# Expert phase: seven early tiles, two PSUM banks for the expert output, bias weighted before the product arrives, direct row offsets, and an earlier second-last output product

A Trainium2 kernel in raw Bass, reviewed for correctness before it was run.

## The reference

~~~python
import numpy as np
import jax
import jax.numpy as jnp
def _softmax(x, axis=-1):
    return jax.nn.softmax(x, axis=axis)
def _gelu(x):
    return jax.nn.gelu(x, approximate=True)
def _silu(x):
    return jax.nn.silu(x)
def _sigmoid(x):
    return jax.nn.sigmoid(x)
def _layernorm(x, axis=-1, eps=1e-05):
    m = jnp.mean(x, axis=axis, keepdims=True)
    v = jnp.var(x, axis=axis, keepdims=True)
    return (x - m) / jnp.sqrt(v + eps)
def _scatter_add(tgt, idx, src, axis=0):
    return tgt.at[idx].add(src)
def _segment_sum(src, seg, n):
    return jax.ops.segment_sum(src, seg, n)
kernel_name = 'mk_conv_attn_hybrid_d2_conv_nhwc768_r4_7c8586'
def setup_inputs(seed: int=0):
    np.random.seed(seed)
    _w = jnp.asarray
    def _rec_inputs():
        import jax
        import jax.numpy as jnp
        _gk = jax.random.key(seed)
        x = -4.65e-05 + 0.9999 * jax.random.normal(jax.random.fold_in(_gk, 1), (16, 16, 16, 192), jnp.float32)
        return x
    x = _rec_inputs()
    def _L0_conv_setup():
        import jax, jax.numpy as jnp
        import numpy as np
        P = 3
        def dct_basis(n, dtype):
            k = jnp.arange(n, dtype=dtype)[:, None]
            i = jnp.arange(n, dtype=dtype)[None, :]
            C = jnp.cos(jnp.pi / n * (i + 0.5) * k)
            scale = jnp.where(k == 0, 1.0 / np.sqrt(n), np.sqrt(2.0 / n)).astype(dtype)
            return C * scale
        key = jax.random.key(seed)
        kf, kw = jax.random.split(key)
        B, H, W, D = (16, 16, 16, 192)
        f = jax.random.normal(kf, (B, H, W, D), dtype=jnp.float32)
        W1 = jax.random.normal(kw, (D, D), dtype=jnp.float32) * 0.02
        b1 = jnp.zeros((D,), dtype=jnp.float32)
        return {'f': f, 'W1': W1, 'b1': b1}
    _L0_conv_all = _L0_conv_setup()
    _L0_conv_in = {k: v for k, v in _L0_conv_all.items() if k in ('W1', 'b1')}
    del _L0_conv_all
    def _L1_attn_setup():
        import jax, jax.numpy as jnp
        import numpy as np
        EPS = 1e-05
        def _layernorm(x, w, b):
            mu = jnp.mean(x, axis=-1, keepdims=True)
            var = jnp.mean(jnp.square(x - mu), axis=-1, keepdims=True)
            return (x - mu) * jax.lax.rsqrt(var + EPS) * w + b
        key = jax.random.key(seed)
        ks = jax.random.split(key, 8)
        B, S, D = (4, 512, 192)
        H = int(2.0 * D)
        QK = 32
        s = lambda fan_in: 1.0 / np.sqrt(fan_in)
        return {'x': jax.random.normal(ks[0], (B, S, D), dtype=jnp.float32), 'ln_w': jnp.ones((D,), jnp.float32), 'ln_b': jnp.zeros((D,), jnp.float32), 'W_hidden': jax.random.normal(ks[1], (H * 2, D), jnp.float32) * s(D), 'b_hidden': jnp.zeros((H * 2,), jnp.float32), 'W_qk': jax.random.normal(ks[2], (QK, D), jnp.float32) * s(D), 'b_qk': jnp.zeros((QK,), jnp.float32), 'gamma': jax.random.normal(ks[3], (2, QK), jnp.float32) * 0.02, 'beta': jnp.zeros((2, QK), jnp.float32), 'W_out': jax.random.normal(ks[4], (D, H), jnp.float32) * s(H), 'b_out': jnp.zeros((D,), jnp.float32)}
    _L1_attn_all = _L1_attn_setup()
    _L1_attn_in = {k: v for k, v in _L1_attn_all.items() if k in ('ln_w', 'ln_b', 'W_hidden', 'b_hidden', 'W_qk', 'b_qk', 'gamma', 'beta', 'W_out', 'b_out')}
    del _L1_attn_all
    def _L1_ffn_setup():
        import jax, jax.numpy as jnp
        import numpy as np
        B, S, H, F, E, TOP_K = (4, 512, 192, 768, 8, 2)
        key = jax.random.key(seed)
        ks = jax.random.split(key, 6)
        x = jax.random.normal(ks[0], (B, S, H), dtype=jnp.float32)
        Wr = jax.random.normal(ks[1], (E, H), dtype=jnp.float32) * 0.02
        Wi = jax.random.normal(ks[2], (E, F, H), dtype=jnp.float32) * 0.02
        bi = jnp.zeros((E, F), dtype=jnp.float32)
        Wo = jax.random.normal(ks[3], (E, H, F), dtype=jnp.float32) * 0.02
        bo = jnp.zeros((E, H), dtype=jnp.float32)
        return {'x': x, 'Wr': Wr, 'Wi': Wi, 'bi': bi, 'Wo': Wo, 'bo': bo}
    _L1_ffn_all = _L1_ffn_setup()
    _L1_ffn_in = {k: v for k, v in _L1_ffn_all.items() if k in ('Wr', 'Wi', 'bi', 'Wo', 'bo')}
    del _L1_ffn_all
    return {'x': x, 'L0_conv_W1': _L0_conv_in['W1'], 'L0_conv_b1': _L0_conv_in['b1'], 'L1_attn_ln_w': _L1_attn_in['ln_w'], 'L1_attn_ln_b': _L1_attn_in['ln_b'], 'L1_attn_W_hidden': _L1_attn_in['W_hidden'], 'L1_attn_b_hidden': _L1_attn_in['b_hidden'], 'L1_attn_W_qk': _L1_attn_in['W_qk'], 'L1_attn_b_qk': _L1_attn_in['b_qk'], 'L1_attn_gamma': _L1_attn_in['gamma'], 'L1_attn_beta': _L1_attn_in['beta'], 'L1_attn_W_out': _L1_attn_in['W_out'], 'L1_attn_b_out': _L1_attn_in['b_out'], 'L1_ffn_Wr': _L1_ffn_in['Wr'], 'L1_ffn_Wi': _L1_ffn_in['Wi'], 'L1_ffn_bi': _L1_ffn_in['bi'], 'L1_ffn_Wo': _L1_ffn_in['Wo'], 'L1_ffn_bo': _L1_ffn_in['bo']}
def reference(x, L0_conv_W1, L0_conv_b1, L1_attn_ln_w, L1_attn_ln_b, L1_attn_W_hidden, L1_attn_b_hidden, L1_attn_W_qk, L1_attn_b_qk, L1_attn_gamma, L1_attn_beta, L1_attn_W_out, L1_attn_b_out, L1_ffn_Wr, L1_ffn_Wi, L1_ffn_bi, L1_ffn_Wo, L1_ffn_bo):
    import jax
    import jax.numpy as jnp
    def _L0_conv_ref(f, W1, b1):
        import jax, jax.numpy as jnp
        import numpy as np
        P = 3
        def dct_basis(n, dtype):
            k = jnp.arange(n, dtype=dtype)[:, None]
            i = jnp.arange(n, dtype=dtype)[None, :]
            C = jnp.cos(jnp.pi / n * (i + 0.5) * k)
            scale = jnp.where(k == 0, 1.0 / np.sqrt(n), np.sqrt(2.0 / n)).astype(dtype)
            return C * scale
        B, H, W, D = f.shape
        Hp = (H + P - 1) // P * P
        Wp = (W + P - 1) // P * P
        if Hp != H or Wp != W:
            f = jnp.pad(f, ((0, 0), (0, Hp - H), (0, Wp - W), (0, 0)), mode='edge')
        C = dct_basis(P, f.dtype)
        x = f.reshape(B, Hp // P, P, Wp // P, P, D).transpose(0, 1, 3, 2, 4, 5)
        x = jnp.einsum('ap,bhwpqd->bhwaqd', C, x)
        x = jnp.einsum('bhwaqd,cq->bhwacd', x, C)
        x = jax.nn.gelu(jnp.einsum('...i,oi->...o', x, W1) + b1, approximate=False)
        x = jnp.einsum('pa,bhwpqd->bhwaqd', C, x)
        x = jnp.einsum('bhwaqd,qc->bhwacd', x, C)
        out = x.transpose(0, 1, 3, 2, 4, 5).reshape(B, Hp, Wp, D)
        return out[:, :H, :W, :]
    def _L1_attn_ref(x, ln_w, ln_b, W_hidden, b_hidden, W_qk, b_qk, gamma, beta, W_out, b_out):
        import jax, jax.numpy as jnp
        import numpy as np
        EPS = 1e-05
        def _layernorm(x, w, b):
            mu = jnp.mean(x, axis=-1, keepdims=True)
            var = jnp.mean(jnp.square(x - mu), axis=-1, keepdims=True)
            return (x - mu) * jax.lax.rsqrt(var + EPS) * w + b
        seq_len = x.shape[-2]
        normed = _layernorm(x, ln_w, ln_b)
        hg = jax.nn.silu(jnp.einsum('bsd,hd->bsh', normed, W_hidden) + b_hidden)
        v, gate = jnp.split(hg, 2, axis=-1)
        Z = jax.nn.silu(jnp.einsum('bsd,qd->bsq', normed, W_qk) + b_qk)
        q = Z * gamma[0] + beta[0]
        k = Z * gamma[1] + beta[1]
        sim = jnp.einsum('bid,bjd->bij', q, k) / seq_len
        A = jnp.square(jax.nn.relu(sim))
        V = jnp.einsum('bij,bjd->bid', A, v) * gate
        out = jnp.einsum('bih,dh->bid', V, W_out) + b_out
        return out + x
    def _L1_ffn_ref(x, Wr, Wi, bi, Wo, bo):
        import jax, jax.numpy as jnp
        import numpy as np
        B, S, H, F, E, TOP_K = (4, 512, 192, 768, 8, 2)
        xf = x.reshape(-1, x.shape[-1])
        router_logits = jnp.einsum('th,eh->te', xf, Wr)
        topk_vals, topk_idx = jax.lax.top_k(router_logits, TOP_K)
        routing_weights = jax.nn.softmax(topk_vals, axis=-1)
        h = jnp.einsum('th,efh->etf', xf, Wi) + bi[:, None, :]
        h = jax.nn.gelu(h, approximate=False)
        expert_out = jnp.einsum('etf,ehf->eth', h, Wo) + bo[:, None, :]
        expert_out = jnp.transpose(expert_out, (1, 0, 2))
        gathered = jnp.take_along_axis(expert_out, topk_idx[:, :, None], axis=1)
        out = jnp.einsum('tk,tkh->th', routing_weights, gathered)
        return out.reshape(x.shape)
    def _gn(v, G=32, eps=1e-05):
        B_, H_, W_, C_ = v.shape
        g = v.reshape(B_, H_, W_, G, C_ // G)
        m = jnp.mean(g, axis=(1, 2, 4), keepdims=True)
        s = jnp.var(g, axis=(1, 2, 4), keepdims=True)
        return ((g - m) / jnp.sqrt(s + eps)).reshape(v.shape)
    def _ln_c(v, eps=1e-06):
        m = jnp.mean(v, axis=-1, keepdims=True)
        s = jnp.var(v, axis=-1, keepdims=True)
        return (v - m) / jnp.sqrt(s + eps)
    def _ln_t(v, eps=1e-05):
        m = jnp.mean(v, axis=-1, keepdims=True)
        s = jnp.var(v, axis=-1, keepdims=True)
        return (v - m) / jnp.sqrt(s + eps)
    def _to_tokens(v):
        B_, H_, W_, C_ = v.shape
        return v.reshape(B_, H_ * W_, C_)
    def _from_tokens(t, like):
        return t.reshape(like.shape)
    x = x + _L0_conv_ref(_gn(x), L0_conv_W1, L0_conv_b1)
    t = _to_tokens(x)
    t = t + _L1_attn_ref(_ln_t(t), L1_attn_ln_w, L1_attn_ln_b, L1_attn_W_hidden, L1_attn_b_hidden, L1_attn_W_qk, L1_attn_b_qk, L1_attn_gamma, L1_attn_beta, L1_attn_W_out, L1_attn_b_out)
    t = t + _L1_ffn_ref(_ln_t(t), L1_ffn_Wr, L1_ffn_Wi, L1_ffn_bi, L1_ffn_Wo, L1_ffn_bo)
    x = _from_tokens(t, x)
    return x
_drawn_inputs = setup_inputs
def setup_inputs(seed=0):
    import zlib
    import numpy as np
    out = dict(_drawn_inputs(seed))
    spreads = {'L0_conv_b1': (0.0, 0.1),
     'L1_attn_ln_w': (1.0, 0.6),
     'L1_attn_ln_b': (0.0, 0.8),
     'L1_attn_b_hidden': (0.0, 0.8),
     'L1_attn_b_qk': (0.0, 0.8),
     'L1_attn_beta': (0.0, 0.8),
     'L1_attn_b_out': (0.0, 2.0),
     'L1_ffn_bi': (0.0, 2.0),
     'L1_ffn_bo': (0.0, 2.0)}
    factors = {'L1_attn_W_hidden': 8.0,
     'L1_attn_W_qk': 8.0,
     'L1_attn_gamma': 8.0,
     'L1_attn_W_out': 8.0,
     'L1_ffn_Wr': 28.674,
     'L1_ffn_Wi': 37.293,
     'L1_ffn_Wo': 24.685}
    for name, (base, spread) in spreads.items():
        noise = np.random.default_rng([zlib.crc32(name.encode()), seed]).standard_normal(out[name].shape)
        drawn = base * np.exp(spread * noise) if base else spread * noise
        out[name] = jnp.asarray(drawn.astype(out[name].dtype))
    for name, factor in factors.items():
        out[name] = (out[name] * factor).astype(out[name].dtype)
    return out
~~~

## The kernel before

This version passed the check below.

Parts that the change does not touch are left out, as marked.

~~~python
from contextlib import ExitStack
import numpy as np
import concourse.bass as bass
from concourse import mybir
IMAGES, SIDE, D = 16, 16, 192
TOKENS = IMAGES * SIDE * SIDE
SEQ = SIDE * SIDE
P = 128
HALVES = SEQ // P
GROUPS = 32
GC = D // GROUPS
BLOCK = 3
BROWS = -(-SIDE // BLOCK)
FCH = 2 * BROWS * BLOCK * BLOCK
NFC = BROWS // 2
KC = 96
NKC = D // KC
HID = 2 * D
QK = 32
EXPERTS, FF = 8, 768
FCHUNKS = FF // P
KA = P
KB = D - P
BIAS_HI, BIAS_LO = KB, 96
KBB = BIAS_LO + 1
VR = HID + EXPERTS
SLICE = VR + HID
OUT_W = D + EXPERTS
assert 2 * KB == P and BIAS_LO > BIAS_HI
REGION = TOKENS + P
SPARE = EXPERTS * REGION
ID, WEIGHT, DATA = 0, 1, 2
ROW = DATA + D
WIDE = D + KB
ROWS_P = TOKENS // P
TWO = 2 * P
HALF_TILES = (2 * TOKENS + EXPERTS * (P - 1)) // P
PAIRS = (HALF_TILES - EXPERTS) // 2
SINGLES = HALF_TILES - 2 * PAIRS
MOE_TILES = PAIRS + SINGLES
assert TWO == SEQ and PAIRS % 2 == 1 and SINGLES >= EXPERTS
MAX_PAIRS = TOKENS // TWO
FIRST_TILES = 5
FIRST_IMAGES = IMAGES - 4
assert FIRST_TILES % 2 == 1 and FIRST_TILES < PAIRS
assert 2 * FIRST_IMAGES * SEQ - EXPERTS * (TWO - 1) > FIRST_TILES * TWO
LN_EPS = 1e-5
SCALED = IMAGES - 4
X_GROUPS = (1, 1, 2, 4, 8)
assert sum(X_GROUPS) == IMAGES
_WIDTHS = [("ident", P), ("ones", P), ("before", P), ("fwd0", 2 * FCH), ("fwd1", 2 * FCH),
           ("inv0a", P), ("inv0b", P), ("inv1b", P), ("inv1c", P), ("expert_no", EXPERTS),
# ... lines 53 to 55 left out
CONST_AT, CONST_W = {}, 0
# ... lines 57 to 109 left out
class Chain:
# ... lines 111 to 117 left out
    def link(self, ins):
        self.mark(ins)
        self.wait()
def pipeline(eng, step, first, last, ahead, behind, unroll=1, parity=False, chain=None, per=0, upto=None, skip=0):
    assert not parity or unroll == 2
    def run(i, odd):
# ... lines 124 to 141 left out
def build(nc, x, consts, w1, b1, ln_w, ln_b, w_hid, w_qk, b_hid, b_qk, b_i, gamma, beta, w_out, w_out_t, b_out, b_col, w_r,
          w_i, w_o, b_o, out):
    f32, f32r, i32, bf16 = mybir.dt.float32, mybir.dt.float32r, mybir.dt.int32, mybir.dt.bfloat16
    ALU, ACT, AX = mybir.AluOpType, mybir.ActivationFunctionType, mybir.AxisListType
    ds = bass.ds
    lists = nc.dram_tensor("lists", (SPARE + TWO, ROW), f32, kind="Internal").ap()
    ctx = ExitStack()
    with ctx:
        def sb(name, shape, dt=f32):
            return ctx.enter_context(nc.sbuf_tensor(name, shape, dt))
        def sem(name):
            return ctx.enter_context(nc.semaphore(name))
# ... lines 154 to 158 left out
        X = sb("X", [P, IMAGES * HALVES, D])
# ... lines 160 to 257 left out
        LATE = 3
# ... lines 259 to 273 left out
        b_o_sb = sb("b_o_sb", [P, EXPERTS, D])
        slot_rows = conv_only[:, 0:4 * slot_width].rearrange("p (b t c) -> p b t c", b=2, t=2)
        meta = sb("meta", [P, MOE_TILES, 2, 2], i32)
        later_parts = (nA_hi, nA_lo, nB)
        second_parts = (w_hi[:, 0, 0:TWO], w_hi[:, 0, TWO:2 * TWO], w_hi[:, 1, 0:TWO])
        y_at = CONST_AT["fwd0"][0]
        assert y_at + 4 * D <= CONST_AT["inv1c"][1]
        y_sb = const[:, y_at:y_at + 4 * D].rearrange("p (b t c) -> p b t c", b=2, t=2)
        y_row = sb("y_row", [P, 2, 2], i32)
        y_id = sb("y_id", [P, 2, 2], i32)
        no_offset = sb("no_offset", [P, 2], i32)
        ps = ctx.enter_context(nc.psum_tensor("ps", [P, 8, 512], f32))
        ps_coef = ps[0:KC, 0:2, 0:NFC * FCH]
        ps_mix = ps[:, 2:4, :].rearrange("p b (k c) -> p (b k) c", c=256)[0:FCH, 0:NFC, 0:D]
        ps_conv = ps[:, 4, 0:HALVES * D].rearrange("p (t c) -> p t c", c=D)
        ps_gsum, ps_gsq = ps[:, 5, 0:GROUPS], ps[:, 6, 0:GROUPS]
        ps_nT = ps[:, 0, :].rearrange("p (k n) -> p k n", k=2)
        ps_z = ps[0:QK, 1, 0:SEQ]
        ps_sim = ps[:, 1, :].rearrange("p (t n) -> p t n", t=HALVES)
        ps_v = ps[:, 2:4, 0:HID]
# ... lines 294 to 299 left out
        ps_table = [ps[0:1, 7, 0:2 * P], ps[0:1, 4, 0:2 * P], ps[0:1, 5, 0:2 * P]]
        prep_at = np.cumsum([0, HID, QK, 2 * EXPERTS, HID // P * EXPERTS]).tolist()
        ps_b_hid, ps_b_qk = ps[0:KBB, 7, 0:HID], ps[0:KBB, 7, prep_at[1]:prep_at[2]]
        ps_sums = ps[:, 7, prep_at[2]:prep_at[3]].rearrange("p (n e) -> p n e", n=2)
        ps_out_r = ps[:, 7, prep_at[3]:prep_at[4]].rearrange("p (c e) -> p c e", e=EXPERTS)
        ps_h = ps[:, 0:FCHUNKS // 2, :].rearrange("p b (c n) -> p b c n", c=2)
        def ps_sT(j):
            bank = {0: 0, 1: 5}.get(j, 3) if isinstance(j, int) else 3
            return ps[:, bank, :].rearrange("p (k n) -> p k n", k=2)
        ps_y = ps[:, 7, 0:2 * D].rearrange("p (t c) -> p t c", c=D)
        ld_const, ld_rest, ld_w1, ld_attn, ld_exp = (sem(f"ld_{n}") for n in ("const", "rest", "w1", "attn", "exp"))
        ld_x = [sem(f"ld_x{n}") for n in range(len(X_GROUPS))]
        ld_hid, ld_prep, wide_done, prep_ps, prep_done = (
            sem(n) for n in ("ld_hid", "ld_prep", "wide_done", "prep_ps", "prep_done"))
        ld_wi, id_done = sem("ld_wi"), [sem(f"id_done_{n}") for n in ("even", "odd")]
        we_hi_done, we_done = sem("we_hi_done"), sem("we_done")
        hi_done, parts_done = sem("hi_done"), sem("parts_done")
        nT_hi_done, nB_bias_done = sem("nT_hi_done"), sem("nB_bias_done")
        bf_set = sem("bf_set")
        ones_set = sem("ones_set")
        dve_self, pool_self = sem("dve_self"), sem("pool_self")
        gsum_in, gsum_done = sem("gsum_in"), sem("gsum_done")
        xc_done, sq_done = sem("xc_done"), sem("sq_done")
        gsq_in, gsq_done, grs_done, xn_done = sem("gsq_in"), sem("gsq_done"), sem("grs_done"), sem("xn_done")
# ... lines 324 to 354 left out
        CONV = dict(first=-4, last=IMAGES, ahead=4, behind=1, unroll=2, parity=True)
        ATTN = dict(first=-1, last=IMAGES, ahead=4, behind=1, unroll=2)
        MOE = dict(first=1, last=MOE_TILES, ahead=1, behind=1, unroll=2, parity=True, upto=PAIRS)
# ... lines 358 to 371 left out
        def tiles(i):
            return ds(i * HALVES, HALVES)
        def grouped(ap):
            return ap.rearrange("p t (g c) -> p t g c", c=GC)
        def over_channels(ap):
            return ap.unsqueeze(1).unsqueeze(3).broadcast_to((P, HALVES, GROUPS, GC))
        def pad_lists(eng, experts, done):
            eng.wait_ge(ends_done, 1)
            for e in experts:
                at = eng.value_load(list_end[0:1, e:e + 1], min_val=e * REGION, max_val=e * REGION + TOKENS)
                eng.dma_start(lists[ds(at, P), :], pad_rows[:, :]).then_inc(done, 16)
        @block.sync
        def _(sp):
            split = CONST_AT["ones"][1]
            sp.dma_start(const[:, 0:split], consts[:, 0:split]).then_inc(ld_const, 16)
            first = 0
            for n, (group, images) in enumerate(zip(ld_x, X_GROUPS)):
                here = slice(first * HALVES, (first + images) * HALVES)
                sp.dma_start(X[:, here, :], x[:, here, :]).then_inc(group, 16)
                first += images
                if n == 1:
# ... lines 393 to 407 left out
            sp.dma_start(b_out_sb[:, :], b_out.partition_broadcast(P)).then_inc(ld_attn, 16)
            sp.dma_start(b_o_sb[:, :, :], b_o.partition_broadcast(P)).then_inc(ld_attn, 16)
            for e in range(EXPERTS - LATE):
                sp.dma_start(we_all[:, e, :], w_i[:, e, :]).then_inc(ld_wi, 16)
            for e in range(EXPERTS):
                sp.dma_start(w_o_sb[:, e, :, :], w_o[:, e, :, :]).then_inc(ld_exp, 16)
            sp.wait_ge(pads_ready, 1)
            sp.dma_start(out[TOKENS:TOKENS + P, :], pad_rows[:, DATA:ROW]).then_inc(stored, 16)
            for n in range(2):
                sp.dma_start(lists[SPARE + n * P:SPARE + (n + 1) * P, :], pad_rows[:, :]).then_inc(padded, 16)
            ov = out[0:TOKENS, :].rearrange("(p n) c -> p n c", p=P)
            def store(i):
                wait_alone(sp, t2_done, i + 1, ld_const)
                sp.dma_start(ov[:, tiles(i), :], X[:, tiles(i), :]).then_inc(stored, 16)
            sp.wait_ge(prep_done, 2)
            for e in range(EXPERTS - LATE, EXPERTS):
                sp.dma_start(we_all[:, e, :], w_i[:, e, :]).then_inc(ld_wi, 16)
            with sp.Fori(0, IMAGES - 2) as i:
                store(i)
            def load_tile(j, odd):
                at = sp.value_load(tile_row[0:1, ds(j, 1)], min_val=0, max_val=SPARE)
                n = rows_of(j)
                sp.dma_start(slot_rows[:, odd, 0:n, 0:ROW],
                             lists[ds(at, n * P), :].rearrange("(p t) c -> p t c", t=n)).then_inc(rows_in[odd], 16)
            sp.wait_ge(tiles_done, 2)
            sp.wait_ge(scattered, 16 * 2 * HALVES * FIRST_IMAGES)
            for j in range(2):
                load_tile(j, j)
            store(IMAGES - 2)
            def load_next(j, odd):
                wait_alone(sp, sT_ps, j - 1, ld_const)
                sp.wait_ge(meta_done, j - 1)
                load_tile(j, odd)
            for j in range(2, FIRST_TILES):
                if j == FIRST_TILES - 1:
                    store(IMAGES - 1)
                load_next(j, j % 2)
            pad_lists(sp, range(EXPERTS // 2), padded)
            sp.wait_ge(tiles_done, 6)
            sp.wait_ge(padded, 16 * (EXPERTS // 2 + 2))
            sp.wait_ge(padded_late, 16 * (EXPERTS // 2))
            sp.wait_ge(scattered, 16 * 2 * HALVES * IMAGES)
            load_next(FIRST_TILES, FIRST_TILES % 2)
            with sp.Fori(FIRST_TILES + 1, PAIRS - 1, 2) as j:
                for odd in range(2):
                    load_next(j + odd, odd)
            for j in range(PAIRS - 1, MOE_TILES):
                load_next(j, j % 2)
        @block.gpsimd
        def _(pool):
# ... lines 458 to 465 left out
            chain.link(pool.memset(ln_b_wide, 0.0))
            pool.wait_ge(ld_const, 16)
            def widen():
                pool.wait_ge(ld_hid, 16 * 4)
                pool.wait_ge(ld_prep, 16 * 6)
                for row in (BIAS_HI, BIAS_LO):
                    pool.tensor_copy(ln_b_wide[:, :, row:row + 1], ln_sb[:, 1, :].unsqueeze(2))
                for k in range(NKC):
                    last = pool.tensor_scalar(b_wide[:, k, :], K("ones", KC), b_col_sb[:, k:k + 1], None, ALU.mult)
                last.then_inc(wide_done, 1)
            def set_up_lists():
                chain.link(pool.memset(pad_rows[:, :], 0.0))
                chain.link(pool.memset(no_offset[:, :], 0))
                chain.link(pool.memset(minus_half[:, :], -0.5))
                chain.link(pool.memset(next_ids[:, :], HALVES))
                pool.wait_ge(ld_rest, 16)
                chain.link(pool.tensor_copy(pad_rows[:, ID:ID + 1].bitcast(i32), K("pad_id")))
                pool.tensor_copy(list_at[:, :], K("list_base")).then_inc(pads_ready, 1)
                for rows in (row_a, row_b):
                    chain.link(pool.tensor_copy(rows[:, :, ID:ID + 1].bitcast(i32), K("ids").unsqueeze(2)))
                chain.link(pool.tensor_copy(before_bf[:, :], K("before")))
                pool.tensor_copy(ones_bf[:, :], K("ones")).then_inc(bf_set, 1)
                pool.wait_ge(bf_set, 1)
            def conv_step(i, odd):
                if isinstance(i, int) and i == IMAGES - 2:
                    set_up_lists()
                if not absent(i + 3):
                    wait(pool, xn_done, i + 2)
                    wait(pool, sq_done, i + 2)
                    wait_alone(pool, gmean_done, i + 4, ld_const)
                    pool.tensor_tensor(grouped(xc[:, 1 - odd, :, :]), grouped(X[:, tiles(i + 3), :]),
                                       over_channels(gmean[:, :]), ALU.subtract).then_inc(xc_done, 1)
                if isinstance(i, int) and i == 0:
                    widen()
                if not absent(i + 2):
                    wait_alone(pool, grs_done, i + 3, ld_const)
                    wait(pool, coef_ps, i + 2)
                    pool.tensor_tensor(grouped(xn[:, :, :]), grouped(xc[:, odd, :, :]),
                                       over_channels(grs[:, :]), ALU.mult).then_inc(xn_done, 1)
            pipeline(pool, conv_step, **CONV)
            def attn_step(i):
                r = i - 1
                if not absent(r):
                    wait_alone(pool, u_var_done, r + 1, ld_const)
                    wait(pool, u_done, r)
                    pool.tensor_tensor(u_pow[:, :], u_var[:, :], minus_half[:, :], ALU.pow).then_inc(u_pow_done, 1)
                if not absent(i):
                    whole = X[:, tiles(i), :]
                    wait_alone(pool, sum_done, i + 1, ld_const)
                    pool.tensor_tensor(whole, whole, b_out_sb[:, :].unsqueeze(1).broadcast_to((P, HALVES, D)),
                                       ALU.add).then_inc(base_done, 1)
                if not absent(r):
                    wait(pool, scattered, r * (16 * 2 * HALVES))
                    for rows, ids_done in ((row_a, ids_a_done), (row_b, ids_b_done)):
                        ids = rows[:, :, ID:ID + 1].bitcast(i32)
                        pool.tensor_tensor(ids, ids, next_ids[:, :].unsqueeze(2), ALU.add).then_inc(ids_done, 1)
                    wait_alone(pool, row_a_done, r + 1, ld_const)
                    pool.tensor_copy(row_b[:, :, DATA:ROW], row_a[:, :, DATA:ROW]).then_inc(row_b_done, 1)
                    wait_alone(pool, ids_a_done, r + 1, ld_const)
                    pool.wait_ge(ids_b_done, r + 1)
                    pool.wait_ge(row_b_done, r + 1)
# ... lines 527 to 530 left out
                            pool.indirect_dma_start(
                                out=lists, out_offset=bass.IndirectOffsetOnAxis(ap=slots[:, c, t:t + 1], axis=0),
                                in_=rows[:, t, :], in_offset=None).then_inc(scattered, 16)
            pool.wait_ge(ld_attn, 16 * 5)
            pipeline(pool, attn_step, **ATTN)
            pad_lists(pool, range(EXPERTS // 2, EXPERTS), padded_late)
            pool.wait_ge(stored, 16 * (IMAGES + 1))
            def add_rows(j, odd, nth):
                n = rows_of(j)
                pool.wait_ge(y_done[odd], nth)
                wait(pool, added, added_before(j))
                pool.tensor_tensor(y_id[:, odd, 0:n], y_row[:, odd, 0:n], no_offset[:, 0:n],
                                   ALU.add).then_inc(id_done[odd], 1)
                wait_alone(pool, id_done[odd], nth, ld_const)
                for t in range(n):
                    pool.indirect_dma_start(
                        out=out, out_offset=bass.IndirectOffsetOnAxis(ap=y_id[:, odd, t:t + 1], axis=0),
                        in_=y_sb[:, odd, t, :], in_offset=None, compute_op=ALU.add).then_inc(added, 16)
            for j in range(2):
                add_rows(j, j, 1)
            with pool.Fori(2, PAIRS // 2 + 1) as nth:
                for odd in range(2):
                    add_rows((nth - 1) * 2 + odd, odd, nth)
            for j in range(PAIRS - 1, MOE_TILES):
                add_rows(j, j % 2, j // 2 + 1)
        @block.scalar
        def _(act):
# ... lines 558 to 608 left out
            pipeline(act, conv_step, **CONV)
            def base_of(i):
                wait_alone(act, normed_done, i + 1, ld_const)
                for t in range(HALVES):
                    at = ds(i * HALVES + t, 1)
                    last = act.activation(X[:, at, :], X[:, at, :], ACT.Identity, bias=r_bias[:, at],
                                          scale=r_scale[:, at])
                last.then_inc(sum_done, 1)
            def weights_high(j, odd):
                if isinstance(j, int) and j == FIRST_TILES:
                    act.wait_ge(tiles_done, 6)
                e = act.value_load(tile_expert[0:1, ds(j, 1)], min_val=0, max_val=EXPERTS - 1)
                wait(act, h_ps, (j - 1) * (FCHUNKS // 2))
                for k in range(2):
                    here = slice(k * FF, (k + 1) * FF)
                    act.activation(we_hi[:, odd, here].unsqueeze(1), we_all[:, ds(e, 1), here],
                                   ACT.Copy).then_inc(we_hi_done, 1)
            def rows_high(j):
                n = rows_of(j) * P
# ... lines 628 to 641 left out
            def attn_step(i):
# ... lines 643 to 676 left out
                if not absent(r):
                    wait(act, scattered, r * (16 * 2 * HALVES))
                    act.wait_ge(diff_done, r + 1)
                    act.activation(tanh_d[:, :], diff[:, :], ACT.Tanh, scale=0.5).then_inc(tanh_done, 1)
                    wait_alone(act, u_done, r + 1, ld_const)
                    for t in range(HALVES):
                        at = ds(r * HALVES + t, 1)
# ... lines 684 to 686 left out
                if last_image(i + 1):
                    act.wait_ge(ld_wi, 16 * EXPERTS)
                    act.wait_ge(tiles_done, 2)
                    weights_high(0, 0)
            pipeline(act, attn_step, **ATTN)
            def moe_step(j, odd):
                if not absent(j + 1, MOE_TILES):
                    weights_high(j + 1, 1 - odd)
# ... lines 695 to 698 left out
            pipeline(act, moe_step, **dict(MOE, first=2), skip=4)
            act.wait_ge(added, added_before(MOE_TILES))
            act.wait_ge(stored, 16 * (IMAGES + 1))
        @block.vector
        def _(dve):
            chain = Chain(dve, dve_self)
            INV_GROUP = 1.0 / (SEQ * GC)
# ... lines 706 to 749 left out
            def low_parts(i):
                wait_alone(dve, nT_hi_done, i + 1, ld_const)
                dve.tensor_tensor(nA_lo[:, :], ps_nT[:, 0, :], nA_hi.bitcast(f32), ALU.subtract)
                dve.tensor_tensor(nB[KB:P, :], ps_nT[KB:P, 1, :], nB[KB:P, :].bitcast(f32),
                                  ALU.subtract).then_inc(nT_done, 1)
            def conv_step(i, odd):
# ... lines 756 to 772 left out
                if not absent(i - 1):
                    wait_alone(dve, conv_read, i, ld_const)
                    dve.bn_stats(stats[:, 0, :], X[:, ds((i - 1) * HALVES, 1), :])
                if not absent(i + 2):
# ... lines 777 to 883 left out
            def count(r):
                dve.wait_ge(prefix_ps, r + 1)
                chain.link(dve.tensor_tensor(slot[:, 0, :], list_at[:, :], ps_rows_before, ALU.add))
                dve.tensor_tensor(slot[:, 1, :], slot[:, 0, :], in_first[:, :], ALU.add)
                dve.tensor_tensor(list_at[:, :], list_at[:, :], ps_rows_all, ALU.add).then_inc(prefix_read, 1)
            def place(r):
                wait_alone(dve, prefix_read, r + 1, ld_const)
                wait(dve, scattered, r * (16 * 2 * HALVES))
                both = slot[:, :, :].rearrange("p t e -> p (t e)").unsqueeze(1).broadcast_to(
# ... lines 893 to 936 left out
            def finish_tokens(r):
                dve.wait_ge(out_ps, r + 1)
                dve.wait_ge(base_done, r + 1)
                dve.tensor_tensor(X[:, tiles(r), :], X[:, tiles(r), :], ps_out[:, :, 0:D], ALU.add).then_inc(t2_done, 1)
                wait_alone(dve, t2_done, r + 1, ld_const)
                token_moments(r)
                wait(dve, u_pow_done, r)
# ... lines 944 to 946 left out
                dve.tensor_tensor(both_parts[:, :, :], ps_out[:, :, D:OUT_W], from_base[:, :, :],
                                  ALU.add).then_inc(out_read, 1)
            def logits_of_base(i):
                dve.wait_ge(v_done, i + 1)
                wait(dve, out_read, i)
                for t in range(HALVES):
                    a = a_scale[:, ds(i * HALVES + t, 1)]
# ... lines 954 to 956 left out
            def logits_of_tokens(r):
                wait_alone(dve, out_read, r + 1, ld_const)
                for t in range(HALVES):
                    dve.scalar_tensor_tensor(logits[:, t, :], r_sum, mean_left[:, t:t + 1], both_parts[:, t, :],
                                             ALU.mult, ALU.add)
                dve.drain()
            def scale_tokens(r):
                wait_alone(dve, u_pow_done, r + 1, ld_const)
                work = newton[:, 0:HALVES]
                chain.link(dve.tensor_tensor(work, u_neg[:, :], u_pow[:, :], ALU.mult))
# ... lines 967 to 973 left out
            def twin(j, odd):
                n = rows_of(j)
                dve.wait_ge(rows_in[odd], (j - odd) * 8 + 16)
                dve.tensor_copy(slot_rows[:, odd, 0:n, ROW:], slot_rows[:, odd, 0:n, DATA + KA:ROW]
                                ).then_inc(twin_done, 1)
            def weights_low(j, odd):
                e = dve.value_load(tile_expert[0:1, ds(j, 1)], min_val=0, max_val=EXPERTS - 1)
                for k in range(2):
                    here = slice(k * FF, (k + 1) * FF)
                    wait_alone(dve, we_hi_done, 2 * j + 1 + k, ld_const)
                    last = dve.tensor_tensor(we_lo[:, odd, here].unsqueeze(1), we_all[:, ds(e, 1), here],
                                             we_hi[:, odd, here].bitcast(f32).unsqueeze(1), ALU.subtract)
                last.then_inc(we_done, 1)
            def rows_low(j, odd):
                n = rows_of(j)
                hi, lo, both = row_parts(j)
                turned = ps_sT(j)
                wait_alone(dve, sT_hi_done, j + 1, ld_const)
                dve.tensor_tensor(lo[:, 0:n * P], turned[:, 0, 0:n * P], hi[:, 0:n * P].bitcast(f32), ALU.subtract)
                dve.tensor_tensor(both[KB:P, 0:n * P], turned[KB:P, 1, 0:n * P], both[KB:P, 0:n * P].bitcast(f32),
                                  ALU.subtract).then_inc(sT_done, 1)
                dve.tensor_copy(meta[:, ds(j, 1), 0:n, :],
                                slot_rows[:, odd, 0:n, ID:WEIGHT + 1].bitcast(i32).unsqueeze(1)).then_inc(meta_done, 1)
            def attn_step(i):
                r = i - 1
# ... lines 999 to 1007 left out
                if not absent(r):
                    logits_of_tokens(r)
                    choose(r)
                if not absent(i + 1) and not under_conv(i + 1):
                    low_parts(i + 1)
                if last_image(i + 1):
                    dve.wait_ge(table_ps, 1)
                    store_table(0, 0, FIRST_TILES, 0)
                if last_image(i):
                    weights_low(0, 0)
                    rows_low(0, 0)
                if not absent(i):
                    dve.wait_ge(gate_done, i + 1)
                    for k, (lo, hi) in enumerate(((0, 2), (2, 3))):
                        dve.wait_ge(av_ps, 2 * i + 1 + k)
                        dve.tensor_tensor(gatedT[:, lo:hi, :], ps_av[:, lo:hi, :], gateT[:, lo:hi, :],
                                          ALU.mult).then_inc(gated_done, 1)
                if last_image(r):
                    weights_low(2, 0)
                    rows_low(2, 0)
                if not absent(r):
                    scale_tokens(r)
                if last_image(i):
                    rows_low(1, 1)
                    weights_low(1, 1)
                if not absent(i + 1):
                    query_key(i + 1)
                if isinstance(i, int) and i == 0:
                    first_scales(SCALED * HALVES, IMAGES * HALVES)
                    second_scales(SCALED * HALVES, IMAGES * HALVES)
                if not absent(r):
                    count(r)
                    place(r)
# ... lines 1041 to 1050 left out
            def moe_step(j, odd):
                if not absent(j + 1, MOE_TILES) and not (isinstance(j, int) and j == 1):
                    twin(j + 1, 1 - odd)
                    weights_low(j + 1, 1 - odd)
                    rows_low(j + 1, 1 - odd)
                if isinstance(j, int) and j == 2:
                    count_tiles(list_at[:, :], list_first[:, :], P, FIRST_TILES, TWO)
                    list_tiles(list_first[:, :], TWO, 1)
                    after_pairs(single_first[:, :], list_first[:, :], PAIRS)
                    count_tiles(list_at[:, :], single_first[:, :], 0, 0, P)
                    list_tiles(single_first[:, :], P, 2)
                if isinstance(j, int) and j == 3:
                    dve.wait_ge(table_ps, 2)
                    store_table(1, FIRST_TILES, PAIRS, FIRST_TILES)
                    store_table(2, PAIRS, MOE_TILES, 0)
                if not absent(j - 1, MOE_TILES):
                    p = j - 1
                    n = rows_of(p)
                    e = dve.value_load(tile_expert[0:1, ds(p, 1)], min_val=0, max_val=EXPERTS - 1)
                    dve.wait_ge(y_ps, p + 1)
                    wait(dve, added, added_before(p - 1))
                    here = y_sb[:, 1 - odd, 0:n, :]
                    dve.tensor_tensor(here, ps_y[:, 0:n, :], b_o_sb[:, ds(e, 1), :].broadcast_to((P, n, D)),
                                      ALU.add).then_inc(y_read, 1)
                    dve.tensor_copy(y_row[:, 1 - odd, 0:n].unsqueeze(1), meta[:, ds(p, 1), 0:n, 0])
                    dve.wait_ge(y_read, p + 1)
                    for t in range(n):
                        w = meta[:, ds(p, 1), t, 1:2].bitcast(f32)
                        last = dve.tensor_scalar(y_sb[:, 1 - odd, t, :], y_sb[:, 1 - odd, t, :],
                                                 w.rearrange("p a b -> p (a b)"), None, ALU.mult)
                    last.then_inc(y_done[1 - odd], 1)
            pipeline(dve, moe_step, **MOE, skip=2)
        @block.tensor
        def _(pe):
            pe.wait_ge(ld_const, 16)
            pe.wait_ge(ones_set, 4)
            def mm(dst, lhsT, rhs, start=True, stop=True):
                return pe.matmul(dst, lhsT, rhs, start=start, stop=stop)
            def turn_rows(dst, rows, here):
                pe.transpose(dst[:, 0, here], rows[:, 0:KA], K("ident"))
                return pe.transpose(dst[:, 1, here], rows[:, KA:WIDE], K("ident"))
# ... lines 1092 to 1125 left out
            def conv_step(i, odd):
# ... lines 1127 to 1146 left out
                if not absent(i + 4):
                    pe.wait_ge(gsum_in, i + 5)
                    wait(pe, gmean_done, i + 4)
                    mm(ps_gsum, K("ones"), gsum[:, :]).then_inc(gsum_done, 1)
                if isinstance(i, int) and i == IMAGES - 1:
                    transpose_normed(0)
# ... lines 1153 to 1156 left out
                if not absent(i):
# ... lines 1158 to 1161 left out
                    mm(ps_conv[:, 1, :], K("inv1b", FCH), mixed[:, 1, :], True, False)
                    mm(ps_conv[:, 1, :], K("inv1c", FCH), mixed[:, 2, :], False, True).then_inc(conv_ps, 1)
                if not absent(i + 3):
                    pe.wait_ge(gsq_in, i + 4)
                    wait(pe, grs_done, i + 3)
                    mm(ps_gsq, K("ones"), gsq[:, :]).then_inc(gsq_done, 1)
            pipeline(pe, conv_step, **CONV)
            pe.wait_ge(ld_attn, 16 * 5)
# ... lines 1170 to 1180 left out
                pe.wait_ge(nT_done, i + 1)
                pe.wait_ge(nB_bias_done, i + 1)
                products(ps_z, w_qk_hi, w_qk_lo, slice(0, QK), False).then_inc(z_ps, 1)
            def gates(c):
                return products(ps_gate[:, c, :], w_hi, w_lo, slice(VR + c * P, VR + (c + 1) * P), False)
            def attend(c):
                for t in range(HALVES):
                    last = mm(ps_av[:, c, :], v_sb[:, t, c * P:(c + 1) * P], attnT[:, t, :], t == 0, t == HALVES - 1)
                return last
            def input_product(j, odd):
                n = rows_of(j) * P
                hi, lo, both = row_parts(j)
                pe.wait_ge(we_done, j + 1)
                pe.wait_ge(sT_done, j + 1)
                e = None
                for f in range(FCHUNKS):
                    if f == 3 and not absent(j - 1, MOE_TILES):
                        e = pe.value_load(tile_expert[0:1, ds(j - 1, 1)], min_val=0, max_val=EXPERTS - 1)
                    if f % 2 == 0:
                        wait(pe, h_done, (j - 1) * (FCHUNKS // 2) + f // 2 + 1)
                    a, b = (slice(k * FF + f * P, k * FF + (f + 1) * P) for k in range(2))
                    pairs = ((we_hi[:, odd, a], hi[:, 0:n]), (we_hi[:, odd, a], lo[:, 0:n]),
                             (we_hi[:, odd, b], both[:, 0:n]), (we_lo[:, odd, b], both[:, 0:n]),
                             (we_lo[:, odd, a], hi[:, 0:n]))
                    for k, (w, x_part) in enumerate(pairs):
                        last = mm(ps_h[:, f // 2, f % 2, 0:n], w, x_part, k == 0, k == len(pairs) - 1)
# ... lines 1207 to 1213 left out
                    here = slice(t * P, (t + 1) * P)
                    last = turn_rows(ps_sT(j), slot_rows[:, odd, t, DATA:], here)
                last.then_inc(sT_ps, 1)
            def output_product(p, odd, e):
                if isinstance(p, int) and p == 0:
                    pe.wait_ge(ld_exp, 16 * EXPERTS)
                if e is None:
                    e = pe.value_load(tile_expert[0:1, ds(p, 1)], min_val=0, max_val=EXPERTS - 1)
                pe.wait_ge(h_done, (p + 1) * (FCHUNKS // 2))
                wait(pe, y_read, p)
                for t in range(rows_of(p)):
                    for f in range(FCHUNKS):
                        last = mm(ps_y[:, t, :], hT[:, odd, f, t * P:(t + 1) * P], w_o_sb[:, ds(e, 1), f, :],
                                  f == 0, f == FCHUNKS - 1)
                last.then_inc(y_ps, 1)
            def attn_step(i):
                r = i - 1
                if not absent(i):
                    for t in range(HALVES):
                        last = products(ps_vr[:, t, :], w_hi, w_lo, slice(0, VR), True, slice(t * P, (t + 1) * P))
                    last.then_inc(v_ps, 1)
                if not absent(i):
# ... lines 1236 to 1254 left out
                    attend(1).then_inc(av_ps, 1)
                    attend(2).then_inc(av_ps, 1)
                if last_image(i):
                    pe.wait_ge(gate_done, i + 1)
                    turn_tile(1, 1)
                if last_image(r):
                    input_product(0, 0)
                    e = input_product(1, 1)
                    turn_tile(2, 0)
                    output_product(0, 0, e)
                if last_image(i + 1):
                    pe.wait_ge(tiles_done, 2)
                if not absent(r):
                    pe.wait_ge(in_row_done, r + 1)
                    wait(pe, prefix_read, r)
                    mm(ps_rows_before, before_bf[:, :], in_row[:, :])
                    mm(ps_rows_all, ones_bf[:, :], in_row[:, :]).then_inc(prefix_ps, 1)
                if not absent(i + 1):
                    z_product(i + 1)
                if not absent(i):
                    wait(pe, out_read, i)
                    pe.wait_ge(gated_done, 2 * i + 2)
                    for t in range(HALVES):
                        for c in range(HID // P):
                            last = mm(ps_out[:, t, :], gatedT[:, c, t * P:(t + 1) * P], w_out_sb[:, c, :],
                                      c == 0, c == HID // P - 1)
                    last.then_inc(out_ps, 1)
            pipeline(pe, attn_step, **ATTN)
            def moe_step(j, odd):
                e = None
                if not absent(j, MOE_TILES):
                    e = input_product(j, odd)
                if not absent(j + 1, MOE_TILES):
                    turn_tile(j + 1, 1 - odd)
                if isinstance(j, int) and j == 3:
                    turn_table((1, 2))
                if isinstance(j, int) and j == FIRST_TILES:
                    pe.wait_ge(tiles_done, 6)
                if not absent(j - 1, MOE_TILES):
                    output_product(j - 1, 1 - odd, e)
            pipeline(pe, moe_step, **dict(MOE, first=2), skip=4)
def kernel(x, L0_conv_W1, L0_conv_b1, L1_attn_ln_w, L1_attn_ln_b, L1_attn_W_hidden, L1_attn_b_hidden,
           L1_attn_W_qk, L1_attn_b_qk, L1_attn_gamma, L1_attn_beta, L1_attn_W_out, L1_attn_b_out,
           L1_ffn_Wr, L1_ffn_Wi, L1_ffn_bi, L1_ffn_Wo, L1_ffn_bo):
    import concourse.bacc as bacc
    from concourse.bass_utils import run_bass_kernel_spmd
    def packed(w, rows):
        w = np.asarray(w)
        w = w.reshape(*w.shape[:-1], w.shape[-1] // rows, rows)
        w = np.swapaxes(w, -3, -2)
        return np.ascontiguousarray(np.moveaxis(w, -1, 0))
    def columns(v):
        v = np.asarray(v)
        return np.ascontiguousarray(np.stack([v[0:KA], np.tile(v[KA:D], 2)], axis=1))
# ... lines 1309 to 1335 left out
    aps = [nc.dram_tensor(f"in_{n}", a.shape, mybir.dt.from_np(a.dtype), kind="ExternalInput").ap()
           for n, a in arrays.items()]
    out = nc.dram_tensor("out_rows", (TOKENS + P, D), mybir.dt.float32, kind="ExternalOutput").ap()
# ... lines 1339 to 1344 left out
~~~

## The change

The expert phase is shortened at its start and its end. Seven tiles instead of five come from the first table, so the second table can be built over more steps. The expert output alternates between PSUM banks 6 and 7. VectorE prepares weight times bias before the product is ready, then finishes each row block with one fused multiply-add out of PSUM. GpSimd uses the row numbers VectorE writes as scatter offsets, behind a tiny gating instruction. The second-last output product is issued before the last input product.

~~~diff
--- before.py
+++ after.py
@@ -39,9 +39,9 @@
 SINGLES = HALF_TILES - 2 * PAIRS
 MOE_TILES = PAIRS + SINGLES
 assert TWO == SEQ and PAIRS % 2 == 1 and SINGLES >= EXPERTS
 MAX_PAIRS = TOKENS // TWO
-FIRST_TILES = 5
+FIRST_TILES = 7
 FIRST_IMAGES = IMAGES - 4
 assert FIRST_TILES % 2 == 1 and FIRST_TILES < PAIRS
 assert 2 * FIRST_IMAGES * SEQ - EXPERTS * (TWO - 1) > FIRST_TILES * TWO
 LN_EPS = 1e-5
@@ -279,10 +279,10 @@
         y_at = CONST_AT["fwd0"][0]
         assert y_at + 4 * D <= CONST_AT["inv1c"][1]
         y_sb = const[:, y_at:y_at + 4 * D].rearrange("p (b t c) -> p b t c", b=2, t=2)
         y_row = sb("y_row", [P, 2, 2], i32)
-        y_id = sb("y_id", [P, 2, 2], i32)
-        no_offset = sb("no_offset", [P, 2], i32)
+        weighted_b_o = sb("weighted_b_o", [P, 2, D])
+        gate = sb("gate", [1, 3], i32)
         ps = ctx.enter_context(nc.psum_tensor("ps", [P, 8, 512], f32))
         ps_coef = ps[0:KC, 0:2, 0:NFC * FCH]
         ps_mix = ps[:, 2:4, :].rearrange("p b (k c) -> p (b k) c", c=256)[0:FCH, 0:NFC, 0:D]
         ps_conv = ps[:, 4, 0:HALVES * D].rearrange("p (t c) -> p t c", c=D)
@@ -305,14 +305,15 @@
         ps_h = ps[:, 0:FCHUNKS // 2, :].rearrange("p b (c n) -> p b c n", c=2)
         def ps_sT(j):
             bank = {0: 0, 1: 5}.get(j, 3) if isinstance(j, int) else 3
             return ps[:, bank, :].rearrange("p (k n) -> p k n", k=2)
-        ps_y = ps[:, 7, 0:2 * D].rearrange("p (t c) -> p t c", c=D)
+        ps_y = ps[:, 6:8, 0:2 * D].rearrange("p b (t c) -> p b t c", c=D)
         ld_const, ld_rest, ld_w1, ld_attn, ld_exp = (sem(f"ld_{n}") for n in ("const", "rest", "w1", "attn", "exp"))
         ld_x = [sem(f"ld_x{n}") for n in range(len(X_GROUPS))]
         ld_hid, ld_prep, wide_done, prep_ps, prep_done = (
             sem(n) for n in ("ld_hid", "ld_prep", "wide_done", "prep_ps", "prep_done"))
-        ld_wi, id_done = sem("ld_wi"), [sem(f"id_done_{n}") for n in ("even", "odd")]
+        ld_wi, weighted_done = sem("ld_wi"), sem("weighted_done")
+        gate_open = [sem(f"gate_open_{n}") for n in ("even", "odd")]
         we_hi_done, we_done = sem("we_hi_done"), sem("we_done")
         hi_done, parts_done = sem("hi_done"), sem("parts_done")
         nT_hi_done, nB_bias_done = sem("nT_hi_done"), sem("nB_bias_done")
         bf_set = sem("bf_set")
@@ -438,12 +439,13 @@
                 wait_alone(sp, sT_ps, j - 1, ld_const)
                 sp.wait_ge(meta_done, j - 1)
                 load_tile(j, odd)
             for j in range(2, FIRST_TILES):
-                if j == FIRST_TILES - 1:
+                if j == 4:
                     store(IMAGES - 1)
                 load_next(j, j % 2)
-            pad_lists(sp, range(EXPERTS // 2), padded)
+                if j == 4:
+                    pad_lists(sp, range(EXPERTS // 2), padded)
             sp.wait_ge(tiles_done, 6)
             sp.wait_ge(padded, 16 * (EXPERTS // 2 + 2))
             sp.wait_ge(padded_late, 16 * (EXPERTS // 2))
             sp.wait_ge(scattered, 16 * 2 * HALVES * IMAGES)
@@ -474,9 +476,9 @@
                     last = pool.tensor_scalar(b_wide[:, k, :], K("ones", KC), b_col_sb[:, k:k + 1], None, ALU.mult)
                 last.then_inc(wide_done, 1)
             def set_up_lists():
                 chain.link(pool.memset(pad_rows[:, :], 0.0))
-                chain.link(pool.memset(no_offset[:, :], 0))
+                chain.link(pool.memset(gate[:, :], 0))
                 chain.link(pool.memset(minus_half[:, :], -0.5))
                 chain.link(pool.memset(next_ids[:, :], HALVES))
                 pool.wait_ge(ld_rest, 16)
                 chain.link(pool.tensor_copy(pad_rows[:, ID:ID + 1].bitcast(i32), K("pad_id")))
@@ -536,16 +538,16 @@
             pad_lists(pool, range(EXPERTS // 2, EXPERTS), padded_late)
             pool.wait_ge(stored, 16 * (IMAGES + 1))
             def add_rows(j, odd, nth):
                 n = rows_of(j)
+                wait(pool, gate_open[odd], nth - 1)
                 pool.wait_ge(y_done[odd], nth)
                 wait(pool, added, added_before(j))
-                pool.tensor_tensor(y_id[:, odd, 0:n], y_row[:, odd, 0:n], no_offset[:, 0:n],
-                                   ALU.add).then_inc(id_done[odd], 1)
-                wait_alone(pool, id_done[odd], nth, ld_const)
+                pool.tensor_tensor(gate[:, 1 + odd:2 + odd], gate[:, 0:1], gate[:, 0:1], ALU.add
+                                   ).then_inc(gate_open[odd], 1)
                 for t in range(n):
                     pool.indirect_dma_start(
-                        out=out, out_offset=bass.IndirectOffsetOnAxis(ap=y_id[:, odd, t:t + 1], axis=0),
+                        out=out, out_offset=bass.IndirectOffsetOnAxis(ap=y_row[:, odd, t:t + 1], axis=0),
                         in_=y_sb[:, odd, t, :], in_offset=None, compute_op=ALU.add).then_inc(added, 16)
             for j in range(2):
                 add_rows(j, j, 1)
             with pool.Fori(2, PAIRS // 2 + 1) as nth:
@@ -614,9 +616,9 @@
                     last = act.activation(X[:, at, :], X[:, at, :], ACT.Identity, bias=r_bias[:, at],
                                           scale=r_scale[:, at])
                 last.then_inc(sum_done, 1)
             def weights_high(j, odd):
-                if isinstance(j, int) and j == FIRST_TILES:
+                if isinstance(j, int) and j == FIRST_TILES - 1:
                     act.wait_ge(tiles_done, 6)
                 e = act.value_load(tile_expert[0:1, ds(j, 1)], min_val=0, max_val=EXPERTS - 1)
                 wait(act, h_ps, (j - 1) * (FCHUNKS // 2))
                 for k in range(2):
@@ -1013,9 +1015,8 @@
                 if last_image(i + 1):
                     dve.wait_ge(table_ps, 1)
                     store_table(0, 0, FIRST_TILES, 0)
                 if last_image(i):
-                    weights_low(0, 0)
                     rows_low(0, 0)
                 if not absent(i):
                     dve.wait_ge(gate_done, i + 1)
                     for k, (lo, hi) in enumerate(((0, 2), (2, 3))):
@@ -1027,8 +1028,9 @@
                     rows_low(2, 0)
                 if not absent(r):
                     scale_tokens(r)
                 if last_image(i):
+                    weights_low(0, 0)
                     rows_low(1, 1)
                     weights_low(1, 1)
                 if not absent(i + 1):
                     query_key(i + 1)
@@ -1056,31 +1058,35 @@
                 if isinstance(j, int) and j == 2:
                     count_tiles(list_at[:, :], list_first[:, :], P, FIRST_TILES, TWO)
                     list_tiles(list_first[:, :], TWO, 1)
                     after_pairs(single_first[:, :], list_first[:, :], PAIRS)
+                if isinstance(j, int) and j == 3:
                     count_tiles(list_at[:, :], single_first[:, :], 0, 0, P)
                     list_tiles(single_first[:, :], P, 2)
-                if isinstance(j, int) and j == 3:
+                if isinstance(j, int) and j == 4:
                     dve.wait_ge(table_ps, 2)
                     store_table(1, FIRST_TILES, PAIRS, FIRST_TILES)
                     store_table(2, PAIRS, MOE_TILES, 0)
                 if not absent(j - 1, MOE_TILES):
                     p = j - 1
                     n = rows_of(p)
                     e = dve.value_load(tile_expert[0:1, ds(p, 1)], min_val=0, max_val=EXPERTS - 1)
+                    weights = [meta[:, ds(p, 1), t, 1:2].bitcast(f32).rearrange("p a b -> p (a b)") for t in range(n)]
+                    wait(dve, y_read, p)
+                    for t in range(n):
+                        last = dve.tensor_scalar(weighted_b_o[:, t, :].unsqueeze(1), b_o_sb[:, ds(e, 1), :], weights[t],
+                                                 None, ALU.mult)
+                    last.then_inc(weighted_done, 1)
+                    wait_alone(dve, weighted_done, p + 1, ld_const)
                     dve.wait_ge(y_ps, p + 1)
                     wait(dve, added, added_before(p - 1))
-                    here = y_sb[:, 1 - odd, 0:n, :]
-                    dve.tensor_tensor(here, ps_y[:, 0:n, :], b_o_sb[:, ds(e, 1), :].broadcast_to((P, n, D)),
-                                      ALU.add).then_inc(y_read, 1)
-                    dve.tensor_copy(y_row[:, 1 - odd, 0:n].unsqueeze(1), meta[:, ds(p, 1), 0:n, 0])
-                    dve.wait_ge(y_read, p + 1)
                     for t in range(n):
-                        w = meta[:, ds(p, 1), t, 1:2].bitcast(f32)
-                        last = dve.tensor_scalar(y_sb[:, 1 - odd, t, :], y_sb[:, 1 - odd, t, :],
-                                                 w.rearrange("p a b -> p (a b)"), None, ALU.mult)
-                    last.then_inc(y_done[1 - odd], 1)
-            pipeline(dve, moe_step, **MOE, skip=2)
+                        last = dve.scalar_tensor_tensor(y_sb[:, 1 - odd, t, :], ps_y[:, 1 - odd, t, :], weights[t],
+                                                        weighted_b_o[:, t, :], ALU.mult, ALU.add)
+                    last.then_inc(y_read, 1)
+                    dve.tensor_copy(y_row[:, 1 - odd, 0:n].unsqueeze(1), meta[:, ds(p, 1), 0:n, 0]
+                                    ).then_inc(y_done[1 - odd], 1)
+            pipeline(dve, moe_step, **MOE, skip=4)
         @block.tensor
         def _(pe):
             pe.wait_ge(ld_const, 16)
             pe.wait_ge(ones_set, 4)
@@ -1186,16 +1192,18 @@
             def attend(c):
                 for t in range(HALVES):
                     last = mm(ps_av[:, c, :], v_sb[:, t, c * P:(c + 1) * P], attnT[:, t, :], t == 0, t == HALVES - 1)
                 return last
+            def last_tile(j):
+                return isinstance(j, int) and j == MOE_TILES - 1
             def input_product(j, odd):
                 n = rows_of(j) * P
                 hi, lo, both = row_parts(j)
                 pe.wait_ge(we_done, j + 1)
                 pe.wait_ge(sT_done, j + 1)
                 e = None
                 for f in range(FCHUNKS):
-                    if f == 3 and not absent(j - 1, MOE_TILES):
+                    if f == 3 and not absent(j - 1, MOE_TILES) and not last_tile(j):
                         e = pe.value_load(tile_expert[0:1, ds(j - 1, 1)], min_val=0, max_val=EXPERTS - 1)
                     if f % 2 == 0:
                         wait(pe, h_done, (j - 1) * (FCHUNKS // 2) + f // 2 + 1)
                     a, b = (slice(k * FF + f * P, k * FF + (f + 1) * P) for k in range(2))
@@ -1219,12 +1227,12 @@
                     pe.wait_ge(ld_exp, 16 * EXPERTS)
                 if e is None:
                     e = pe.value_load(tile_expert[0:1, ds(p, 1)], min_val=0, max_val=EXPERTS - 1)
                 pe.wait_ge(h_done, (p + 1) * (FCHUNKS // 2))
-                wait(pe, y_read, p)
+                wait(pe, y_read, p - 1)
                 for t in range(rows_of(p)):
                     for f in range(FCHUNKS):
-                        last = mm(ps_y[:, t, :], hT[:, odd, f, t * P:(t + 1) * P], w_o_sb[:, ds(e, 1), f, :],
+                        last = mm(ps_y[:, odd, t, :], hT[:, odd, f, t * P:(t + 1) * P], w_o_sb[:, ds(e, 1), f, :],
                                   f == 0, f == FCHUNKS - 1)
                 last.then_inc(y_ps, 1)
             def attn_step(i):
                 r = i - 1
@@ -1260,8 +1268,9 @@
                 if last_image(r):
                     input_product(0, 0)
                     e = input_product(1, 1)
                     turn_tile(2, 0)
+                    pe.wait_ge(out_read, r + 1)
                     output_product(0, 0, e)
                 if last_image(i + 1):
                     pe.wait_ge(tiles_done, 2)
                 if not absent(r):
@@ -1285,14 +1294,18 @@
                 if not absent(j, MOE_TILES):
                     e = input_product(j, odd)
                 if not absent(j + 1, MOE_TILES):
                     turn_tile(j + 1, 1 - odd)
-                if isinstance(j, int) and j == 3:
+                if isinstance(j, int) and j == 2:
+                    pe.wait_ge(prefix_read, IMAGES)
+                if isinstance(j, int) and j == 4:
                     turn_table((1, 2))
-                if isinstance(j, int) and j == FIRST_TILES:
+                if isinstance(j, int) and j == FIRST_TILES - 2:
                     pe.wait_ge(tiles_done, 6)
-                if not absent(j - 1, MOE_TILES):
+                if not absent(j - 1, MOE_TILES) and not last_tile(j):
                     output_product(j - 1, 1 - odd, e)
+                if last_tile(j + 1):
+                    output_product(j, odd, None)
             pipeline(pe, moe_step, **dict(MOE, first=2), skip=4)
 def kernel(x, L0_conv_W1, L0_conv_b1, L1_attn_ln_w, L1_attn_ln_b, L1_attn_W_hidden, L1_attn_b_hidden,
            L1_attn_W_qk, L1_attn_b_qk, L1_attn_gamma, L1_attn_beta, L1_attn_W_out, L1_attn_b_out,
            L1_ffn_Wr, L1_ffn_Wi, L1_ffn_bi, L1_ffn_Wo, L1_ffn_bo):
~~~

## The check

The check is the build for the chip, then a run in the instruction-level simulator with its race detector on. The run must end, and the outputs must be finite and agree with the reference within bounds. The ways it can end:

A. it passes
B. a data race: two accesses to the same memory (SBUF, PSUM or DRAM) that nothing orders, a PSUM bank conflict among them
C. a semaphore race: a wait that different increments can meet, or an increment or clear that is not ordered with a wait and can change what the wait sees
D. deadlock or hang: instructions wait on each other for ever, whether the build finds the cycle, the simulator stops, or the run times out
E. NaN or inf turns up in an output or on the way
F. wrong values: finite, but they differ from the reference by more than the check allows
G. a read of memory that was never written or still holds another tile's data, or an access out of bounds
H. the build refuses the kernel: no space, an operand or instruction that the hardware rules do not allow, or a check of the builder such as low-precision accumulation
I. the chip stops the program with an error

## The review, before the run

**Constants.** `HALF_TILES` is 9208 // 128 = 71, `PAIRS` 31, `SINGLES` 9, `MOE_TILES` 40. With `FIRST_TILES` = 7 the assertion reads 6144 - 2040 = 4104 > 1792, so it holds. The SP loop now covers 8..29 in 11 trips, between tile 7 before it and tiles 30..39 after it.

**`ps_y` banks.** Tile p uses bank 6 + p % 2. PE waits `wait(pe, y_read, p - 1)`, so tile p-2 has been read. VectorE reads `ps_y[:, 1 - odd, ...]`, which is the parity of p = j-1.

First uses: tile 0 goes to bank 6 after the new `pe.wait_ge(out_read, r + 1)`. Tile 1 goes to bank 7 after `pe.wait_ge(prefix_read, IMAGES)`; the old `y_read` wait no longer implies it. The hidden lines hold `ps_out` and `ps_rows_*`. The two waits fit `ps_out` in bank 6 and the prefix counts in bank 7. `out_read` = 16 also follows `count(14)` in VectorE order. Nothing in PE step 16 precedes `finish_tokens(15)`, so no cycle forms. Tables 1 and 2 use banks 4 and 5, `ps_h` 0–2, later `ps_sT` 3.

**`weighted_b_o`.** The overwrite waits for `y_read` ≥ p, so the fused operations of tile p-1 are done. The read after write has `wait_alone(dve, weighted_done, p + 1, ld_const)`. `meta[p]` is written in step p-1 or earlier, and later self-waits precede its use.

**`y_sb`, `y_row`.** Both are rewritten after `added_before(p - 1)`, so the adds of tile p-2 have landed, including their offset reads. `y_done` now sits on the `y_row` copy, which follows the `y_sb` writes in the same in-order queue. The old code relied on the same rule, with the increment on the last instruction only.

**GpSimd gate.** `gate` is cleared in `set_up_lists`. Its repeated write is ordered by `wait(pool, gate_open[odd], nth - 1)`. The scatter does not wait for the gate to finish, but it reads nothing the gate writes. It only has to follow the waits on `y_done` and `added` earlier in the same queue.

**Tables.** VectorE lists table 1 at step 2 and table 2 at step 3. PE transposes both at step 4, after `turn_tile(5)`. VectorE stores them at step 4, after `rows_low(5)`, taking `tiles_done` to 6. PE and ScalarE wait for 6 in step 5. The first uses of entry 7 are later: ScalarE and VectorE at step 6, PE at step 8. SP waits for 6 only after loading tile 6, so VectorE steps 4 and 5 are never starved. `skip=4` keeps VectorE step 4 unrolled and keeps the loop's parity.

**Tiles 5 and 6.** `load_next` waits for `sT_ps` and `meta_done` of tile j-2. Their rows are full pairs from the first 12 images, already covered by the earlier `scattered` wait. The pads SP now issues first start at `list_end`, beyond those rows. `padded` still reaches 16 * 6.

**End.** At j = 38 PE issues outputs 37 and 38, and at j = 39 none. At j = 40 it issues 39, so `y_ps` reaches 40. Output 38 needs `y_read` ≥ 37 and the gelu of tile 38. Neither needs PE step 39.

**`weights_low(0, 0)` moved.** It still precedes `weights_low(1, 1)`, so `we_done` counts tiles in order. PE first needs it a step later.

**Numerics and operands.** w*y + w*b replaces w*(y + b), an fp32 rounding difference. The fused operation has a single PSUM tensor input, and all operands start at partition 0.

**Least trust.** SBUF space: `weighted_b_o` adds 1536 bytes per partition, while `y_sb` aliases constants and `slot_rows` aliases convolution storage. The SBUF page of the Trainium skill gives about 208 KiB usable per partition, and the hidden allocations prevent an exact sum. Next is the inferred placement of banks 6 and 7.

A 80%, B 6%, C 1%, D 3%, E 0.5%, F 2%, G 1%, H 6%, I 0.5%.

Forecast: A.

## The result

The version passed the check. It also gave the right result on a Trainium2 chip.

## Why

The check passed and the chip run was right. No run with a part left out is shown, so each failure below is reasoned from the code and was not run.

**Two banks for `ps_y`.** Tile p is written to bank 6 or 7 by its parity. PE's wait falls back to `wait(pe, y_read, p - 1)`, which says that tile p-2, the last user of that bank, has been read. As far as this wait goes, VectorE may still be reading tile p-1 in the other bank. Loosening the wait while keeping one bank could have put a TensorE write beside a VectorE read in one bank.

**First use of each bank.** The old wait at tile 1 asked for `y_read` of 1, which VectorE reaches only after its attention steps. The new wait asks for 0 there and orders nothing. `pe.wait_ge(prefix_read, IMAGES)` now stands before output 1. Output 0 had no effective `y_read` wait before either, but it moves from bank 7 to bank 6, and the new `pe.wait_ge(out_read, r + 1)` stands before it. Each of the two waits says directly that the attention results in its bank have been read. That `ps_out` lies in bank 6 and the prefix counts in bank 7 is inferred from where the waits stand.

**Second table and tile loads.** SP loads tiles 2 to 6, then stands at `sp.wait_ge(tiles_done, 6)`, with tile 7 behind it. VectorE step j begins with `twin(j + 1, 1 - odd)`. At step 4 it needs tile 5, which SP issues before its wait for the stores, so the two `store_table` calls at `j == 4` are reached.

PE runs `turn_table((1, 2))` in its own step 4, after `turn_tile(5)`. Had the stores moved to VectorE step 6, `twin(7)` would come first in VectorE's code and wait for tile 7. SP's load of tile 7 would stand behind the wait for those stores, which is a deadlock. With ScalarE's wait before tile 6 as printed, VectorE would stop even sooner: `weights_low(6)` in step 5 waits for `weights_high(6)`, which itself waits for `tiles_done` of 6. VectorE must also still be unrolled at step 4 for `isinstance(j, int)` to hold, which goes with `skip=4`. The body of `pipeline` is left out.

**Pads and last store on SP.** The old tests `j == FIRST_TILES - 1` and "after the loop" meant around tile 4. The new literal 4 keeps the last store before load 4 and the pads after it. Tiles 5 and 6 come after the pads but before the complete scatter is waited for. The assertion covers them: 6144 - 2040 = 4104 rows in full pairs from the first 12 images, against 7 * 256 = 1792.

**Fused bias.** `weighted_b_o` has one copy. Its overwrite waits at `wait(dve, y_read, p)` for the fused operations of tile p-1, and its read waits at `wait_alone(dve, weighted_done, p + 1, ld_const)`. Dropping the second wait would leave a same-engine read after write without a semaphore.

**Direct offsets.** The scatter reads `y_row` after `pool.wait_ge(y_done[odd], nth)`, and `y_done` is now on the `y_row` copy, the last write of the tile. The next overwrite of that parity waits for `added_before(p - 1)`. If that helper counts the tiles before its argument, as its use suggests, the scatters of tile p-2 have completed. Leaving `y_done` on the instruction before the copy would have let offsets be read too early.

**The end.** At j = 38 PE issues outputs 37 and 38, at 39 none, at 40 output 39. Every tile is issued once and in order, so `y_ps` reaches 40. Output 38 needs `y_read` of 37, which VectorE reaches in step 37.

**Not settled.** The evidence does not show the exact SBUF total, the bank of every attention buffer, or whether the small `gate` instruction is needed.

## On a chip

The chip run gave the right result, so nothing is left open for that run, but it shows one timing of the engines and says nothing about speed. The Trainium skill, page "PSUM — Partial Sum Buffer", says that colliding bank accesses are not arbitrated and can return wrong data; freedom from that under other timings rests on the waits in the code and the simulator's race detector.

## The review in hindsight

The forecast was right. The deciding step was the treatment of first uses: the review saw before output 1 that "the old `y_read` wait no longer implies it", and matched each new wait to one bank. The step-by-step count of table stores against tile loads closed the most likely deadlock.

One step was thinner than it looks. The review says "The pads SP now issues first start at `list_end`" and checks the addresses and the `padded` count, but not the wait in front of the pads. `pad_lists` begins with `eng.wait_ge(ends_done, 1)`, and loads 5 and 6 now stand behind it. If `ends_done` came from a VectorE step that needs tile 5, that would be a cycle. The diff helps: the pads still follow load 4, exactly as when `FIRST_TILES` was 5, so their wait sees the same tiles loaded as in the version that passed. The increment of `ends_done` itself is in lines left out.

The claim that no cycle forms at `out_read` also leans on where `finish_tokens(15)` is called, which is not shown.

## What to carry to other kernels

When a buffer is split in two and its wait is loosened by one trip, list what the old wait also ordered at the first trips and which trips now land in a bank they did not use before, and check that each bank's previous user is waited for. When a table is built later, place the store, the loads it gates and the loads it needs in each queue's code order, and check that the store can be reached without any load, or any other engine's step, that itself waits for the store. When a constant that sets positions grows, check which tests should follow it and which should keep their old place.
